# A change to a kernel

A Trainium2 kernel in raw Bass. Each change is traced through the code before it is run; then its result is given, and at the end why.

## The inputs

From the reference program:

~~~python
kernel_name = 'mk_gps_d1_gnn_r32_85af66'
~~~

The reference program's inputs, by name, type and shape:

~~~text
x: float32 [3125, 256]
src: int32 [50000]
dst: int32 [50000]
L0_gnn_W1: float32 [256, 128]
L0_gnn_b1: float32 [128]
L0_gnn_W2: float32 [128, 256]
L0_gnn_b2: float32 [256]
L0_mix_t: float32 [4]
L0_mix_w_qkv: float32 [256, 384]
L0_mix_mem_kv: float32 [2, 4, 32, 4]
L0_mix_w_out: float32 [128, 256]
L0_mix_b_out: float32 [256]
L0_mix_g_out: float32 [256]
L0_mix_g_pre: float32 [256]
L0_ffn_router_w: float32 [8, 256]
L0_ffn_w1: float32 [8, 256, 256]
L0_ffn_b1: float32 [8, 256]
L0_ffn_w2: float32 [8, 256, 256]
L0_ffn_b2: float32 [8, 256]
~~~

## The kernel

This version passes the check below. Parts that the changes do not touch are left out, as marked.

~~~python
from contextlib import ExitStack
import concourse.bass as bass
from concourse import mybir
ALU = mybir.AluOpType
ACT = mybir.ActivationFunctionType
AX = mybir.AxisListType
F32 = mybir.dt.float32
BF16 = mybir.dt.bfloat16
F16 = mybir.dt.float16
F32R = mybir.dt.float32r
I32 = mybir.dt.int32
P = 128
NODES, DIM, HID, EDGES = 3125, 256, 128, 50000
HEADS, HEAD_DIM, MEM = 4, 32, 4
EXPERTS = 8
W = 5
PT = 125
C = 5
SLOTS = C * W
WINDOWS = NODES // W
EDGE_TILES = -(-EDGES // P)
TCH = -(-EDGE_TILES // P)
TLAST = EDGE_TILES - (TCH - 1) * P
STEPS = 1024
CH = STEPS // P
KEYS = SLOTS * W
NO_NODE = 4000
NO_KEY = 1000.0
UNIT = 8
GROUP = 4
UNITS = P // UNIT
PAIR = 2
BUFFERS = 3
SPILLED = CH - BUFFERS
SECOND_ORDER = [*range(SPILLED, CH), *range(SPILLED)]
QKV = 3 * HID
assert EDGE_TILES + WINDOWS - 1 <= STEPS and SLOTS * PT == NODES
TILE_GROUPS = [(n, min(4, SLOTS - n)) for n in range(0, SLOTS, 4)]
class Steps:
    def __init__(self, eng, sem):
        self.eng, self.sem, self.n, self.base = eng, sem, 0, 0
    def did(self, ins):
        ins.then_inc(self.sem, 1)
        self.n += 1
    def wait(self):
        self.eng.wait_ge(self.sem, self.base + self.n)
    def enter(self, i, per):
        self.start, self.per, self.base = self.n, per, i * per
    def leave(self, count):
        assert self.n - self.start == self.per, (self.n - self.start, self.per)
        self.n, self.base = self.start + count * self.per, 0
def gps_layer(nc, x, src, dst, gnn_w1, gnn_b1, gnn_w2, gnn_b2, w_qkv, mem_kv, w_out, b_out, g_out,
              g_pre, router_w, moe_w1, moe_b1, moe_w2, moe_b2, out):
    ctx = ExitStack()
    with ctx:
        def sb(name, shape, dt, scope=ctx):
            return scope.enter_context(nc.sbuf_tensor(name, shape, dt))
        def sem(name):
            return ctx.enter_context(nc.semaphore(name))
        psA, psB, psC, psD = (ctx.enter_context(nc.psum_tensor(f"ps{n}", [P, 1024], F32)) for n in "ABCD")
# ... lines 61 to 74 left out
        scale = sb("scale", [P, 2], F32)
# ... lines 76 to 86 left out
        eb1 = sb("eb1", [P, 2 * EXPERTS], F32)
        comb = sb("comb", [P, SLOTS, EXPERTS], F32)
        SUMS_BYTES = (2 * CH * W * HID * 2 + W * HID * 4 + W * P * 4)
        COUNTS_BYTES = KEYS * P * 2
        HOT_BYTES = 2 * UNIT * (P + KEYS) * 2
        HS2_BYTES = SLOTS * 2 * HID * 2
        COUNTS_AT = SUMS_BYTES + HS2_BYTES + HOT_BYTES
        with ExitStack() as st:
            used = 0
            def early(name, shape, dt):
                nonlocal used
                size = {F32: 4, I32: 4, F16: 2, BF16: 2}[dt]
                for n in shape[1:]:
                    size *= n
                used += size
                return sb(name, shape, dt, st)
            def up_to(offset, name):
                nonlocal used
                assert used <= offset, (name, used, offset)
                if used < offset:
                    sb(f"before_{name}", [P, (offset - used) // 2], F16, st)
                used = offset
# ... lines 109 to 136 left out
            ctx_m = early("ctx_m", [P, P], F32)
            ctxT = early("ctxT", [P, P], F32)
            wmix = early("wmix", [P, DIM], F32)
            zinv = early("zinv", [P, 1], F32)
            wout = early("wout", [P, DIM], F32)
            qT = early("qT", [P, 2, 4 * PT], F32)
            up_to(SUMS_BYTES, "hs2")
            src_slot = early("src_slot", [P, TCH, P], F32)
            q_r = early("q_r", [P, TCH, P], F16)
            q_wt = early("q_wt", [P, TCH, P], F16)
            q_b = early("q_b", [P, TCH, P], F16)
            q_key = early("q_key", [P, TCH, P], F16)
            outside = early("outside", [P, STEPS], BF16)
            r_in = early("r_in", [P, STEPS], BF16)
            iota_s = early("iota_s", [P, STEPS], F16)
            tile_at = early("tile_at", [P, TCH, STEPS], F16)
            up_to(COUNTS_AT, "counts")
            e_dst = early("e_dst", [P, TCH, P], I32)
            e_src = early("e_src", [P, TCH, P], I32)
            dst_w = early("dst_w", [P, TCH, P], I32)
            src_w = early("src_w", [P, TCH, P], I32)
            src_c = early("src_c", [P, TCH, P], I32)
            src_d = early("src_d", [P, TCH, P], F32)
            past = early("past", [P, TCH, STEPS], F16)
            r_hot = early("r_hot", [P, W, STEPS], BF16)
            up_to(COUNTS_AT + COUNTS_BYTES, "second_counts")
            xn = early("xn", [P, SLOTS, DIM], F32)
            up_to(COUNTS_AT + 2 * COUNTS_BYTES, "qkv")
            qkv = early("qkv", [P, SLOTS, QKV + 1], F32)
            gout_all = early("gout_all", [P, DIM], F32)
            mix = qkv[:, :, HID:QKV]
        with ExitStack() as st:
            part2 = sb("part2", [P, 2, CH, W * HID], F16, st)
            post = sb("post", [P, W * HID], F32, st)
            aggT = sb("aggT", [P, W, P], F32, st)
            experts_from = st.pop_all()
            hs2 = sb("hs2", [P, SLOTS, 2, HID], F16, st)
            hot_b = sb("hot_b", [P, 2, UNIT // PAIR, P, PAIR], BF16, st)
            hot_k = sb("hot_k", [P, 2, UNIT // PAIR, KEYS, PAIR], BF16, st)
            counts = sb("counts", [P, BUFFERS, P, KEYS], F16, st)
            counts5 = counts[:, :, :, :].rearrange("p r s (a d) -> p r a d s", d=W)
        kept = nc.dram_tensor("kept_counts", [SPILLED, P, P * KEYS], F16).ap()
        with ExitStack() as st:
            w_hi = sb("w_hi", [P, 2, EXPERTS, 2, DIM], F32R, st)
            with ExitStack() as raw:
                w_raw = sb("w_raw", [P, 2, EXPERTS, 2, DIM], F32, raw)
# ... lines 183 to 247 left out
        acc_mixed = sem("acc_mixed")
        acc_xn_ok = sem("acc_xn_ok")
        hot_ready = sem("hot_ready")
        built = sem("built")
        counts_ok = sem("counts_ok")
        summed = sem("summed")
        sums_high_ok = sem("sums_high_ok")
        sums_low_ok = sem("sums_low_ok")
        tok_ok = sem("tok_ok")
        tok_added = sem("tok_added")
        token_high_ok = sem("token_high_ok")
        token_full_ok = sem("token_full_ok")
        token_low_ok = sem("token_low_ok")
# ... lines 261 to 285 left out
        hs_low_ok = sem("hs_low_ok")
# ... lines 287 to 298 left out
        HALVES = ((0, 312, 0), (311, 314, 1))
        assert HALVES[1][0] + HALVES[1][1] == W * PT
        def out_place(f, d):
            bank = (3 * f + d // 2) % 4
            at = 512 * (bank % 2) + DIM * (d % 2)
            return (psC, psD)[bank // 2][0:PT, at:at + DIM]
        TOKEN_PARTS = ((0, 0, W, psA[:, 0:W * P]), (1, 0, 3, psA[:, W * P:8 * P]), (1, 3, W, psC[:, 512:512 + 2 * P]))
        x_v = x.rearrange("(c p m) f -> p c (m f)", p=PT, m=W)
        acc_v = acc[:, :, :].rearrange("p (c m) f -> p c (m f)", m=W)
        @block.sync
        def _(sp):
            full = (TCH - 1) * P
            n_last = EDGES // P - full
            tail = EDGES - (EDGES // P) * P
            sp.wait_ge(pads, 4)
            for e_sb, e in ((e_dst, dst), (e_src, src)):
                sp.dma_start(e_sb[:, 0:TCH - 1, :], e[0:full * P].rearrange("(c p e) -> p c e", p=P, e=P)).then_inc(in_edges, 16)
                sp.dma_start(e_sb[0:n_last, TCH - 1, :], e[full * P:(full + n_last) * P].rearrange("(p e) -> p e", e=P)).then_inc(in_edges, 16)
                sp.dma_start(e_sb[n_last:n_last + 1, TCH - 1, 0:tail], e[(full + n_last) * P:EDGES].rearrange("(p e) -> p e", p=1)).then_inc(in_edges, 16)
            ends = dst[0:(EDGES // P) * P].rearrange("(t e) -> t e", e=P)[:, P - 1:P]
            sp.dma_start(prev_dst[1:P, 0:1], ends[0:P - 1, :], allow_slow_non_contiguous=True).then_inc(in_edges, 16)
            for c in range(1, TCH):
                k = P if c < TCH - 1 else TLAST
                sp.dma_start(prev_dst[0:k, c:c + 1], ends[c * P - 1:c * P - 1 + k, :],
                             allow_slow_non_contiguous=True).then_inc(in_edges, 16)
            for lo, hi in ((0, 112), (112, PT)):
                sp.dma_start(acc_v[lo:hi], x_v[lo:hi]).then_inc(in_x, 16)
            loads = [
                (wcat[:, :, 0:HID], gnn_w1.rearrange("(k p) f -> p k f", p=P)),
                (wcat[:, :, HID:HID + QKV], w_qkv.rearrange("(k p) f -> p k f", p=P)),
                (mem_k[:, :], mem_kv[0].rearrange("h d m -> (h d) m")),
                (mem_v[:, :], mem_kv[1].rearrange("h d m -> (h d) m")),
                (wout[:, :], w_out),
                (w2g[:, :], gnn_w2),
                (b1_all[:, :], gnn_b1.rearrange("(a f) -> a f", a=1).to_broadcast([P, HID])),
                (b2_all[:, :], gnn_b2.rearrange("(a f) -> a f", a=1).to_broadcast([P, DIM])),
                (bout_all[:, :], b_out.rearrange("(a f) -> a f", a=1).to_broadcast([P, DIM])),
                (gout_all[:, :], g_out.rearrange("(a f) -> a f", a=1).to_broadcast([P, DIM])),
                (gpre[:, 0:1], g_pre[0:P].rearrange("(p a) -> p a", a=1)),
                (gpre[:, 1:2], g_pre[P:DIM].rearrange("(p a) -> p a", a=1)),
                (rw_nat[:, :], router_w),
                (eb2_raw[0:EXPERTS, :], moe_b2),
                (eb2_raw[32:32 + EXPERTS, :], moe_b2),
                (eb2_raw[64:64 + EXPERTS, :], moe_b2),
                (eb1_nat[:, :], moe_b1.rearrange("e (h p) -> (e h) p", p=P)),
            ]
            for to, frm in loads:
                sp.dma_start(to, frm).then_inc(in_w, 16)
            assert len(loads) == 17
            for k in range(SPILLED):
                sp.wait_ge(counts_ok, UNITS * (k + 1))
                sp.dma_start(kept[k], counts[:, k % BUFFERS].rearrange("p s j -> p (s j)")).then_inc(kept_ok[k], 16)
            for k in range(SPILLED):
                sp.wait_ge(kept_ok[k], 16)
                sp.wait_ge(summed, CH + k + 1)
                sp.dma_start(counts[:, (SPILLED + k) % BUFFERS].rearrange("p s j -> p (s j)"),
                             kept[k]).then_inc(back_ok[k], 16)
            sp.wait_ge(summed, 2 * CH)
            for i, w, loaded in ((0, moe_w1, in_w1), (1, moe_w2, in_w2)):
                sp.dma_start(w_raw[:, i, :, :, :].rearrange("p e k f -> p (e k) f"), w.rearrange("e (k p) f -> p (e k) f", p=P)).then_inc(loaded, 16)
            out_v = out.rearrange("(c p m) f -> p c (m f)", p=PT, m=W)
            for c in range(C):
                sp.wait_ge(weighted, 4 + 3 * EXPERTS * (c + 1))
                for lo, hi in ((0, 112), (112, PT)):
                    sp.dma_start(out_v[lo:hi, c], acc_v[lo:hi, c]).then_inc(stored, 16)
            sp.wait_ge(stored, 32 * C)
        IN_W = 16 * 17
        IN_EDGES = 16 * 10
        @block.gpsimd
        def _(pool):
            pool.memset(e_dst[:, TCH - 1, :], NO_NODE).then_inc(pads, 1)
            pool.memset(e_src[:, TCH - 1, :], 0).then_inc(pads, 1)
            pool.memset(prev_dst[:, :], 0).then_inc(pads, 1)
            pool.memset(eb2_raw[:, :], 0).then_inc(pads, 1)
            kw = dict(allow_small_or_imprecise_dtypes=True)
            pool.iota(t_of[:, :], [[P, TCH]], base=0, channel_multiplier=1, **kw).then_inc(consts, 1)
            pool.iota(iota_s[:, :], [[1, STEPS]], base=0, channel_multiplier=0, **kw).then_inc(consts, 1)
            pool.iota(t_of16[:, :], [[P, TCH]], base=0, channel_multiplier=1, **kw).then_inc(consts, 1)
            pool.iota(s_of[:, :], [[P, CH]], base=0, channel_multiplier=1, **kw).then_inc(consts, 1)
            pool.iota(ident_row[:, :], [[1, P]], base=0, channel_multiplier=0, **kw).then_inc(consts, 1)
            pool.iota(ident_col[:, :], [[0, 1]], base=0, channel_multiplier=1, **kw).then_inc(consts, 1)
            pool.iota(iota_j[:, :, :], [[1, P], [0, PAIR]], base=0, channel_multiplier=0, **kw).then_inc(consts, 1)
            pool.memset(ones16[:, :], 1.0).then_inc(consts, 1)
            pool.memset(ones_row[:, :], 1.0).then_inc(consts, 1)
            for n, i in enumerate((1, 0)):
                if n:
                    pool.wait_ge(merged, 2 * C)
                    pool.memset(comb3[:], 0.0).then_inc(comb3_clear, 1)
                pool.wait_ge(w_hi_ok, n + 1)
                pool.tensor_tensor(w_lo[:, i], w_raw[:, i], w_hi[:, i].bitcast(F32), ALU.subtract).then_inc(w_lo_ok, 1)
        CONSTS = 9
        FIRST = 9
        assert FIRST + P // UNIT == SLOTS
        @block.vector
        def _(v):
# ... lines 394 to 471 left out
            def hot_unit(slot, column):
                cols = bass.ds(column, UNIT)
                for hot, n, val in ((hot_b, P, brow), (hot_k, KEYS, key)):
                    pairs = UNIT // PAIR
                    v.tensor_tensor(hot[:, slot], iota_j[:, 0:n, :].unsqueeze(1).to_broadcast([P, pairs, n, PAIR]),
                                    val[:, cols].rearrange("p (g s) -> p g s", g=pairs).unsqueeze(2).to_broadcast([P, pairs, n, PAIR]),
                                    ALU.is_equal).then_inc(hot_ready, 1)
            qv = qkv[0:PT, :, 0:HID].rearrange("p n (h d) -> p n h d", h=HEADS)
            qr = qred[0:PT, :].rearrange("p (n h) -> p n h", h=HEADS)
            def q_block(c):
                sl = slice(W * c, W * c + W)
                return qv[:, sl], qr[:, sl], qr[:, sl].unsqueeze(3).to_broadcast([PT, W, HEADS, HEAD_DIM])
            def q_softmax_end(c):
                q, r, rb = q_block(c)
                v.wait_ge(q_exp, c + 1)
                st.did(v.tensor_reduce(r, q, AX.X, ALU.add))
                st.wait()
                st.did(v.reciprocal(r, r))
                st.wait()
                v.tensor_tensor(q, q, rb, ALU.mult).then_inc(q_done, 1)
            def block_done(c):
                q, r, rb = q_block(c)
                v.wait_ge(projected_qkv_ok, W * c + W)
                h = hs[0:PT, W * c:W * c + W, :]
                v.tensor_tensor(h, h, dinv[0:PT, W * c:W * c + W].unsqueeze(2).to_broadcast([PT, W, HID]), ALU.mult).then_inc(hs_ok, 1)
                st.did(v.tensor_reduce(r, q, AX.X, ALU.max))
                st.wait()
                v.tensor_tensor(q, q, rb, ALU.subtract).then_inc(q_sub, 1)
                st.did(v.tensor_reduce(kmax_of[0:PT, c, :], qkv[0:PT, W * c:W * c + W, HID:2 * HID].rearrange("p n f -> p f n"), AX.X, ALU.max))
                v.wait_ge(hs_ok, c + 1)
                st.did(v.tensor_reduce(hs_max[0:PT, c + 1:c + 2], h.rearrange("p d f -> p (d f)"), AX.X, ALU.max, apply_absolute_value=True))
            def add_xn(c):
                a = acc[0:PT, W * c:W * c + W, :]
                v.tensor_tensor(a, a, xn[0:PT, W * c:W * c + W, :], ALU.add).then_inc(xn_free, 1)
            def add_b2(c):
                a = acc[0:PT, W * c:W * c + W, :]
                v.wait_ge(xn_free, c + 1)
                v.tensor_tensor(a, a, b2_all[0:PT, :].unsqueeze(1).to_broadcast([PT, W, DIM]), ALU.add).then_inc(acc_xn_ok, 1)
            def add_mix(c):
                m = mix[0:PT, W * c:W * c + W, :]
                for n in range(W * c, W * c + W):
                    ins = v.scalar_tensor_tensor(mix[0:PT, n, :], mix[0:PT, n, :], mnorm[0:PT, n:n + 1], gout_all[0:PT, :], ALU.mult, ALU.mult)
                    ins.then_inc(mix_scaled, 1)
                v.wait_ge(acc_xn_ok, c + 1)
                v.wait_ge(mix_scaled, W * c + W)
                a = acc[0:PT, W * c:W * c + W, :]
                v.tensor_tensor(a, a, m, ALU.add).then_inc(acc_mixed, 1)
# ... lines 519 to 569 left out
            def hs_low(c, n):
                v.wait_ge(hs_high_ok, n + 1)
                v.scalar_tensor_tensor(hs2[0:PT, bass.ds(W * c, W), 1, :], hs[0:PT, bass.ds(W * c, W), :], scale[0:PT, 0:1],
                                       hs2[0:PT, bass.ds(W * c, W), 0, :], ALU.mult, ALU.subtract).then_inc(hs_low_ok, 1)
# ... lines 574 to 599 left out
            v.wait_ge(attention_pe, 4)
            v.tensor_copy(ctxT[:], psB[:, 0:P]).then_inc(attention_dve, 1)
            v.wait_ge(router_in, 1)
            v.tensor_copy(wr[:], psD[:, 0:2 * EXPERTS].rearrange("p (k e) -> p k e", k=2)).then_inc(router_ok, 1)
# ... lines 604 to 607 left out
            v.wait_ge(attention_pe, 5)
            v.tensor_copy(wmix[:], psB[:, 256:256 + DIM]).then_inc(attention_dve, 1)
            for g, (n0, tiles) in enumerate(TILE_GROUPS):
                v.wait_ge(attended, g + 1)
# ... lines 612 to 619 left out
            v.nop().then_inc(second_ok, 2)
            v.wait_ge(norm_ok, 1)
            for c in range(C):
                add_mix(c)
            v.wait_ge(projected_h_ok, SLOTS)
            st.wait()
            def sums_low(place, chunk, nth):
                v.wait_ge(sums_high_ok, nth + 1)
                v.scalar_tensor_tensor(part2[:, 1, chunk, :], (psB, psC)[place % 2][:, 0:W * HID], 1.0 / P, part2[:, 0, chunk, :],
                                       ALU.mult, ALU.subtract).then_inc(sums_low_ok, 1)
            for layer in range(2):
                if layer == 0:
                    for k in range(CH):
                        for unit in range(UNITS * (k + 1) + 2, min(UNITS * (k + 2) + 2, UNITS * CH)):
                            v.wait_ge(built, 2 * unit - 2)
                            hot_unit(unit % 2, UNIT * unit)
                        sums_low(k, k, k)
                else:
                    for i, k in enumerate(SECOND_ORDER):
                        sums_low(i, k, CH + i)
                post_v = post[0:PT, :].rearrange("p (d f) -> p d f", d=W)
                if layer == 0:
                    for c in range(C):
                        v.wait_ge(hs_ok, c + (C + 1))
                        dv = dinv[0:PT, W * c:W * c + W].unsqueeze(2).to_broadcast([PT, W, HID])
                        v.wait_ge(merged, c + 1)
# ... lines 646 to 651 left out
                        st.wait()
                        v.scalar_tensor_tensor(hs[0:PT, bass.ds(W * c, W), :], post_v, 0.0, dv, ALU.max, ALU.mult).then_inc(hs_ok, 1)
                        v.wait_ge(hs_ok, c + (C + 2))
                        st.did(v.tensor_reduce(hs_max[0:PT, bass.ds(c + 1, 1)], hs[0:PT, bass.ds(W * c, W), :].rearrange("p d f -> p (d f)"),
# ... lines 656 to 661 left out
            def token_low(c):
                v.wait_ge(token_high_ok, c + 1)
                cols = slice(W * PT * c, W * PT * (c + 1))
                v.tensor_tensor(tokT_lo[:, :, cols], tokT[:], tokT_hi[:, :, cols].bitcast(F32), ALU.subtract).then_inc(token_low_ok, 1)
# ... lines 666 to 744 left out
            def add_bias2(g, n0, tiles):
                v.wait_ge(bias2_in, g + 1)
                a = acc[0:PT, bass.ds(n0, tiles), :]
                v.tensor_tensor(a, a, (psC, psD)[g % 2][0:PT, 0:DIM * tiles].rearrange("p (t f) -> p t f", f=DIM), ALU.add).then_inc(bias2_ok, 1)
# ... lines 749 to 752 left out
            def take(base, c, f):
                v.wait_ge(down, base + (f + 3))
                v.wait_ge(weighted, 3 * base + (3 * f + 4))
                for d in range(W):
                    a = acc[0:PT, bass.ds(W * c + d, 1), :].rearrange("p a f -> p (a f)")
                    cw = comb[0:PT, bass.ds(W * c + d, 1), f:f + 1].rearrange("p a e -> p (a e)")
                    y = v.scalar_tensor_tensor(a, out_place(f, d), cw, a, ALU.mult, ALU.add)
                    if d % 2 or d == W - 1:
                        y.then_inc(weighted, 1)
# ... lines 762 to 774 left out
        def _(pe):
# ... lines 776 to 804 left out
            def transposes(n):
                pe.wait_ge(xn_ok, n + 1)
                if n >= 2:
                    pe.wait_ge(xn_transposed_ok, n - 1)
                for k in range(2):
                    m = pe.transpose(psB[:, 512 * (n % 2) + P * k:512 * (n % 2) + P * k + PT], xn[0:PT, n, P * k:P * k + P], ident[0:PT, 0:PT])
                m.then_inc(xn_transposed, 1)
            def project(n):
                if n == 0:
                    pe.wait_ge(wcat_ok, 2)
                pe.wait_ge(xn_transposed_ok, n + 1)
                if n >= 2:
                    pe.wait_ge(projected_h_ok, n - 1)
                    pe.wait_ge(projected_qkv_ok, n - 1)
                for k in range(2):
                    m = pe.matmul(psC[0:PT, 512 * (n % 2):512 * (n % 2) + 512], xnT[:, n % 2, k, :], wcat[:, k, :], start=(k == 0), stop=(k == 1))
                m.then_inc(projected, 1)
            def build(g, j, slot, ps):
                if j % 2 == 0:
                    pe.wait_ge(hot_ready, g + 2)
                    if g >= 4:
                        pe.wait_ge(counts_ok, g // 2 - 1)
                bank = 512 * (j % 2)
                for q in range(GROUP):
                    m = pe.matmul(ps[:, bank + KEYS * q:bank + KEYS * q + KEYS], hot_b[:, slot, (GROUP * (j % 2) + q) // PAIR, :, q % PAIR],
                                  hot_k[:, slot, (GROUP * (j % 2) + q) // PAIR, :, q % PAIR],
                                  start=True, stop=True)
                m.then_inc(built, 1)
# ... lines 833 to 843 left out
            def spread_scale(layer):
                pe.wait_ge(max_ok, layer + 1)
                pe.transpose(psD[0:1, 768:768 + PT], hs_max[0:PT, 0:1], ident[0:PT, 0:PT]).then_inc(max_in, 1)
                pe.wait_ge(pow_ok, layer + 1)
                pe.matmul(psD[:, 896:898], ones_row[:, :], top_hs[:, 2:4], start=True, stop=True).then_inc(pow_in, 1)
            pe.wait_ge(attention_dve, 1)
            pe.wait_ge(counts_ok, UNITS)
            pe.transpose(psA[:, 0:PT], kmax[0:PT, :], ident[0:PT, 0:PT]).then_inc(attention_pe, 1)
            pe.wait_ge(attention_dve, 3)
            pe.wait_ge(projected_qkv_ok, SLOTS)
            pe.transpose(psB[0:MEM, 0:P], mem_k[:], ident[:, :])
            pe.transpose(psB[0:MEM, 256:256 + P], mem_v[:], ident[:, :])
            pe.matmul(psA[:, 256:256 + P], kmax_mat[:], ident[:, :], start=True, stop=True).then_inc(attention_pe, 1)
            spread_scale(0)
            pe.wait_ge(attention_dve, 9)
# ... lines 859 to 862 left out
            pe.wait_ge(k_exp, C + 1)
            pe.matmul(psB[:, 512:512 + P + 1], memkT[:], memvT[:], start=False, stop=True).then_inc(attention_pe, 1)
            pe.wait_ge(attention_dve, 13)
            pe.transpose(psB[:, 0:P], ctx_m[:], ident[:, :]).then_inc(attention_pe, 1)
            pe.wait_ge(attention_dve, 14)
            pe.matmul(psB[:, 256:256 + DIM], ctxT[:], wout[:], start=True, stop=True).then_inc(attention_pe, 1)
            pe.wait_ge(q_done, C)
            def q_transposes(g):
                if g >= 2:
                    pe.wait_ge(q_transposed_ok, g - 1)
                n0, tiles = TILE_GROUPS[g]
                for t in range(tiles):
                    m = pe.transpose(psD[:, 512 * (g % 2) + PT * t:512 * (g % 2) + PT * t + PT], qkv[0:PT, n0 + t, 0:HID], ident[0:PT, 0:PT])
                m.then_inc(q_transposed, 1)
# ... lines 877 to 886 left out
                pe.wait_ge(q_transposed_ok, g + 1)
                if g >= 2:
                    pe.wait_ge(attended_ok, g - 1)
                for t in range(tiles):
                    m = pe.matmul((psC, psB)[g % 2][0:PT, DIM * t:DIM * t + DIM], qT[:, g % 2, PT * t:PT * t + PT], wmix[:], start=True, stop=True)
                m.then_inc(attended, 1)
            def add_slot(buf, par, a, start):
                ca = counts5[0:PT, buf, a, :, :]
                ha = hs2[0:PT, a, :, :]
                for d in range(W):
                    for part in range(2):
                        m = pe.matmul((psB, psC)[par][:, HID * d:HID * d + HID], ca[:, d, :], ha[:, part, :],
                                      start=start and part == 0 and d % 4 == 0, stop=part == 1, skip_group_check=True)
                return m
            def merge(c, used, ps=psD):
                pe.wait_ge(merge_used, used)
                for lo, hi in ((0, 512), (512, W * HID)):
                    for k in range(CH):
                        for part in range(2):
                            m = pe.matmul(ps[0:PT, lo:hi], sel[:, k, bass.ds(PT * c, PT)], part2[:, part, k, lo:hi],
                                          start=(k == 0 and part == 0), stop=(k == CH - 1 and part == 1))
                m.then_inc(merged, 1)
            pe.nop().then_inc(down, 2)
            pe.wait_ge(consts, 9)
            pe.nop().then_inc(second_in, 1)
            pe.wait_ge(attended_ok, len(TILE_GROUPS))
            for layer in range(2):
                if layer == 0:
                    for k in range(CH):
                        pe.wait_ge(counts_ok, UNITS * (k + 1))
                        if k >= 2:
                            pe.wait_ge(sums_low_ok, k - 1)
                        pe.wait_ge(hs_low_ok, 1)
                        add_slot(k % BUFFERS, k % 2, 0, True)
                        due = 1
                        for j in range(2 * UNITS if k < CH - 1 else 0):
                            g = 2 * UNITS * (k + 1) + j
                            build(g, j, j // 2 % 2, (psA, psD)[j // 2 % 2])
                            while 2 * UNITS * due < (SLOTS - 3) * (j + 1):
                                if k == 0 and due % W == 0:
                                    pe.wait_ge(hs_low_ok, due // W + 1)
                                add_slot(k % BUFFERS, k % 2, due, False)
                                due += 1
                        for a in range(due, SLOTS):
                            m = add_slot(k % BUFFERS, k % 2, a, False)
                        m.then_inc(summed, 1)
                    pe.wait_ge(sums_low_ok, CH)
                    pe.wait_ge(counts_ok, UNITS * CH)
                    for c in range(C):
                        merge(c, max(c, 1), (psD, psA)[c % 2])
                else:
                    spread_scale(layer)
                    for i, k in enumerate(SECOND_ORDER):
                        if i >= BUFFERS:
                            pe.wait_ge(back_ok[k], 16)
                        pe.wait_ge(sums_low_ok, CH + i - 1)
                        for a in range(SLOTS):
                            if i == 0 and a % W == 0:
                                pe.wait_ge(hs_low_ok, C + a // W + 1)
                            m = add_slot((SPILLED + i) % BUFFERS, i % 2, a, a == 0)
                        m.then_inc(summed, 1)
                    pe.wait_ge(sums_low_ok, 2 * CH - 1)
            def merge_transposed(c):
                if c:
                    pe.wait_ge(second_sums_ok, 2 * c)
                for d in range(W):
                    o = psD[:, PT * d:PT * d + PT] if d < 4 else psD[:, 512:512 + PT]
                    for part in range(2):
                        pe.matmul(o, hs2[0:PT, W * c + d, part, :], diag[0:PT, 0:PT], start=part == 0, stop=False)
                    for k in SECOND_ORDER:
                        if k == SECOND_ORDER[-1] and c == 0 and d == 0:
                            pe.wait_ge(sums_low_ok, 2 * CH)
                        for part in range(2):
                            m = pe.matmul(o, part2[:, part, k, HID * d:HID * d + HID], sel[:, k, PT * c:PT * c + PT],
                                          start=False, stop=(k == SECOND_ORDER[-1] and part == 1))
                m.then_inc(merged, 1)
            def times_w2(c):
                pe.wait_ge(second_sums_ok, 2 * c + 2)
                pe.wait_ge(second_ok, 2 * c + 2)
                for d in range(W):
                    o = psB[0:PT, DIM * d:DIM * d + DIM] if d < 4 else psC[0:PT, 0:DIM]
                    m = pe.matmul(o, aggT[:, d, 0:PT], w2g[:], start=True, stop=True)
                m.then_inc(second_in, 1)
            def token_transposes(c):
                pe.wait_ge(tok_ok, c + 1)
                pe.wait_ge(token_full_ok, 3 * c + 3)
                for j in range(2 * W):
                    o = psA[:, P * j:P * j + PT] if j < 8 else psC[:, 512 + P * (j - 8):512 + P * (j - 8) + PT]
                    m = pe.transpose(o, tok[0:PT, j % W, P * (j // W):P * (j // W) + P], ident[0:PT, 0:PT])
                m.then_inc(tok_transposed, 1)
            THREE = ((0, 0), (0, 1), (1, 0))
            def logits(c):
                pe.wait_ge(token_full_ok, 3 * c + 6)
                for d in range(W):
                    out_cols = psC[0:PT, bass.ds(768 + EXPERTS * W * c + EXPERTS * d, EXPERTS)]
                    for k in range(2):
                        m = pe.matmul(out_cols, tokT[:, k, PT * d:PT * d + PT], wr[:, k, :], start=(k == 0), stop=(k == 1))
                m.then_inc(logit_in, 1)
# ... lines 985 to 996 left out
            def comb_transposes(g, tiles):
                if g == 0:
                    pe.wait_ge(comb3_ok, 1)
                if g >= 2:
                    pe.wait_ge(comb_transposed_ok, g - 1)
                for t in range(tiles):
                    m = pe.transpose(psA[0:96, 512 * (g % 2) + PT * t:512 * (g % 2) + PT * t + PT], comb3[0:PT, 4 * g + t, :], ident[0:PT, 0:PT])
                m.then_inc(comb_transposed, 1)
            def bias2(g, tiles):
                pe.wait_ge(comb_transposed_ok, g + 1)
                if g >= 2:
                    pe.wait_ge(bias2_ok, g - 1)
                for t in range(tiles):
                    m = pe.matmul((psC, psD)[g % 2][0:PT, DIM * t:DIM * t + DIM], combT[:, g % 2, PT * t:PT * t + PT], eb2[:], start=True, stop=True)
                m.then_inc(bias2_in, 1)
# ... lines 1012 to 1016 left out
            def up(E, c, e):
                for h in range(2):
                    pe.wait_ge(hidden_ok, 2 * E + (h + 3))
                    for n, (at, size, _) in enumerate(HALVES):
                        for i, (a, b) in enumerate(THREE):
                            for k in range(2):
                                m = pe.matmul((psA, psB)[h][:, 512 * n:512 * n + size], (w_hi, w_lo)[a][:, 0, e, k, P * h:P * h + P],
                                              (tokT_hi, tokT_lo)[b][:, k, bass.ds(W * PT * c + at, size)],
                                              start=(i == 0 and k == 0), stop=(i == 2 and k == 1))
                    m.then_inc(upped, 1)
# ... lines 1027 to 1046 left out
        def _(act):
# ... lines 1048 to 1053 left out
            def xn_copy(n):
                act.wait_ge(xn_transposed, n + 1)
                if n >= 2:
                    act.wait_ge(projected, n - 1)
                act.copy(xnT[:, n % 2, :, :], psB[:, 512 * (n % 2):512 * (n % 2) + 256].rearrange("p (k q) -> p k q", k=2)[:, :, 0:PT]).then_inc(xn_transposed_ok, 1)
            def q_exponential(c):
                act.wait_ge(q_sub, c + 1)
                act.activation(qkv[0:PT, W * c:W * c + W, 0:HID], qkv[0:PT, W * c:W * c + W, 0:HID], ACT.Exp).then_inc(q_exp, 1)
            def take_counts(unit):
                k, u = unit // UNITS, unit % UNITS
                if u == 0 and k == 2:
                    act.wait_ge(acc_mixed, C)
                if u == 0 and k >= BUFFERS:
                    act.wait_ge(summed, k - BUFFERS + 1)
                    act.wait_ge(kept_ok[k - BUFFERS], 16)
                act.wait_ge(built, 2 * unit + 2)
                act.copy(counts[:, k % BUFFERS, UNIT * u:UNIT * u + UNIT, :].rearrange("p (h s) j -> p h (s j)", h=2),
                         (psA, psD)[unit % 2][:, :].rearrange("p (h x) -> p h x", h=2)[:, :, 0:GROUP * KEYS]).then_inc(counts_ok, 1)
            xn_copy(0)
            for n in range(SLOTS):
                if n + 1 < SLOTS:
                    xn_copy(n + 1)
                act.wait_ge(projected, n + 1)
                act.copy(hs[0:PT, n, :], psC[0:PT, 512 * (n % 2):512 * (n % 2) + HID]).then_inc(projected_h_ok, 1)
                act.activation(qkv[0:PT, n, 0:QKV], psC[0:PT, 512 * (n % 2) + HID:512 * (n % 2) + 512], ACT.Copy,
                               scale=xnorm[0:PT, n:n + 1]).then_inc(projected_qkv_ok, 1)
                if n == FIRST - 4:
                    act.wait_ge(degree_ok, 1)
# ... lines 1082 to 1093 left out
            def hs_high(layer):
                act.wait_ge(scale_ok, layer + 1)
                with act.Fori(0, C) as c:
                    act.activation(hs2[0:PT, bass.ds(W * c, W), 0, :], hs[0:PT, bass.ds(W * c, W), :], ACT.Copy, scale=scale[0:PT, 0:1]).then_inc(hs_high_ok, 1)
            hs_high(0)
            def squares(g):
                act.wait_ge(attended_ok, g + 1)
                for n in range(4 * g, min(4 * g + 4, SLOTS)):
                    sa.did(act.activation(xn[0:PT, n, :], mix[0:PT, n, :], ACT.Square, accum_out=small[0:PT, 2, n:n + 1]))
            act.wait_ge(xn_free, C)
            for g, (n0, tiles) in enumerate(TILE_GROUPS):
                act.wait_ge(q_transposed, g + 1)
                if g >= 2:
                    act.wait_ge(attended, g - 1)
                act.copy(qT[:, g % 2, 0:PT * tiles], psD[:, 512 * (g % 2):512 * (g % 2) + PT * tiles]).then_inc(q_transposed_ok, 1)
                if g >= 2:
                    squares(g - 2)
# ... lines 1111 to 1113 left out
            act.activation(small[0:PT, 3, :], small[0:PT, 2, :], ACT.Sqrt).then_inc(attended_norm_ok, 1)
            act.nop().then_inc(hidden_ok, 4)
            act.nop().then_inc(token_full_ok, 3)
            act.preload_act_table(ACT.Copy)
            act.wait_ge(acc_xn_ok, C)
            for layer in range(2):
                def sums_high(place, chunk, nth):
                    act.wait_ge(summed, nth + 1)
                    act.activation(part2[:, 0, chunk, :], (psB, psC)[place % 2][:, 0:W * HID], ACT.Copy, scale=1.0 / P).then_inc(sums_high_ok, 1)
                if layer == 0:
                    for k in range(CH):
                        for unit in range(UNITS * (k + 1), min(UNITS * (k + 2), UNITS * CH)):
                            take_counts(unit)
                        sums_high(k, k, k)
                    hs_high(1)
                else:
                    act.wait_ge(merged, C)
                    for i, k in enumerate(SECOND_ORDER):
                        sums_high(i, k, CH + i)
            def agg_copy(c):
                act.wait_ge(merged, C + c + 1)
                act.wait_ge(second_in, c + 1)
                act.copy(aggT[:, 0:4, 0:PT], psD[:, 0:4 * PT].rearrange("p (d q) -> p d q", d=4)).then_inc(second_sums_ok, 1)
                act.copy(aggT[:, 4, 0:PT], psD[:, 512:512 + PT]).then_inc(second_sums_ok, 1)
            def std(c):
                act.wait_ge(var_ok, c + 2)
                act.activation(small[0:PT, 3, 0:W], small[0:PT, 2, 0:W], ACT.Sqrt).then_inc(std_ok, 1)
            def token_high(c):
                act.wait_ge(tok_transposed, c + 1)
                if c:
                    act.wait_ge(logit_in, c)
                    act.wait_ge(token_low_ok, c)
                for k, d0, d1, ps in TOKEN_PARTS:
                    act.copy(tokT[:, k, PT * d0:PT * d1].rearrange("p (d q) -> p d q", q=PT),
                             ps.rearrange("p (d q) -> p d q", q=P)[:, :, 0:PT]).then_inc(token_full_ok, 1)
                act.wait_ge(token_full_ok, 3 * c + 6)
                act.copy(tokT_hi[:, :, W * PT * c:W * PT * (c + 1)], tokT[:]).then_inc(token_high_ok, 1)
            def weights_high(i):
                act.wait_ge((in_w1, in_w2)[i], 16)
                act.copy(w_hi[:, i], w_raw[:, i]).then_inc(w_hi_ok, 1)
            agg_copy(0)
            for c in range(C):
# ... lines 1156 to 1168 left out
            for g in range(7):
                size = PT * (4 if g < 6 else 1)
                act.wait_ge(comb_transposed, g + 1)
                if g >= 2:
                    act.wait_ge(bias2_in, g - 1)
                act.copy(combT[:, g % 2, 0:size], psA[0:96, 512 * (g % 2):512 * (g % 2) + size]).then_inc(comb_transposed_ok, 1)
            act.preload_act_table(ACT.Gelu)
            act.wait_ge(router_ok, 2)
# ... lines 1177 to 1190 left out
_INS = ['x', 'src', 'dst', 'L0_gnn_W1', 'L0_gnn_b1', 'L0_gnn_W2', 'L0_gnn_b2', 'L0_mix_w_qkv', 'L0_mix_mem_kv', 'L0_mix_w_out',
        'L0_mix_b_out', 'L0_mix_g_out', 'L0_mix_g_pre', 'L0_ffn_router_w', 'L0_ffn_w1', 'L0_ffn_b1', 'L0_ffn_w2', 'L0_ffn_b2']
_OUTS = [((NODES, DIM), 'float32')]
def kernel(**inputs):
# ... lines 1195 to 1200 left out
    for name in _INS:
        a = _np.ascontiguousarray(inputs[name])
        arrays[f"in_{name}_dram"] = a
        args.append(nc.dram_tensor(f"in_{name}_dram", a.shape, _mybir.dt.from_np(a.dtype), kind="ExternalInput").ap())
    for i, (shape, dtype) in enumerate(_OUTS):
        dt = _mybir.dt.from_np(_np.dtype(dtype))
        args.append(nc.dram_tensor(f"out_{i}_dram", shape, dt, kind="ExternalOutput").ap())
# ... lines 1208 to 1212 left out
~~~

## The check

Each version is built for the chip and then run in the instruction-level simulator with its race detector on. The run must end, and the outputs must be finite and agree with the reference within bounds. A version can fail by a data race, a semaphore race, a deadlock, NaN or inf, wrong values, a read of memory that it has not written, or a refusal by the build. The simulator fills memory that was never written with NaN and refuses most reads of bytes that still belong to an earlier tile.

## Change 1, to the kernel above

~~~diff
--- before.py
+++ after.py
@@ -33,6 +33,8 @@
 BUFFERS = 3
 SPILLED = CH - BUFFERS
 SECOND_ORDER = [*range(SPILLED, CH), *range(SPILLED)]
+SUM_GROUPS = ((0, 1), (2, 3), (4,))
+SG = len(SUM_GROUPS)
 QKV = 3 * HID
 assert EDGE_TILES + WINDOWS - 1 <= STEPS and SLOTS * PT == NODES
 TILE_GROUPS = [(n, min(4, SLOTS - n)) for n in range(0, SLOTS, 4)]
@@ -90,7 +92,7 @@
         COUNTS_BYTES = KEYS * P * 2
         HOT_BYTES = 2 * UNIT * (P + KEYS) * 2
         HS2_BYTES = SLOTS * 2 * HID * 2
-        COUNTS_AT = SUMS_BYTES + HS2_BYTES + HOT_BYTES
+        COUNTS_AT = SUMS_BYTES + HS2_BYTES + HOT_BYTES + 2 * 2 * HID * 4
         with ExitStack() as st:
             used = 0
             def early(name, shape, dt):
@@ -140,6 +142,7 @@
             zinv = early("zinv", [P, 1], F32)
             wout = early("wout", [P, DIM], F32)
             qT = early("qT", [P, 2, 4 * PT], F32)
+            gout_all = early("gout_all", [P, DIM], F32)
             up_to(SUMS_BYTES, "hs2")
             src_slot = early("src_slot", [P, TCH, P], F32)
             q_r = early("q_r", [P, TCH, P], F16)
@@ -163,7 +166,6 @@
             xn = early("xn", [P, SLOTS, DIM], F32)
             up_to(COUNTS_AT + 2 * COUNTS_BYTES, "qkv")
             qkv = early("qkv", [P, SLOTS, QKV + 1], F32)
-            gout_all = early("gout_all", [P, DIM], F32)
             mix = qkv[:, :, HID:QKV]
         with ExitStack() as st:
             part2 = sb("part2", [P, 2, CH, W * HID], F16, st)
@@ -173,6 +175,7 @@
             hs2 = sb("hs2", [P, SLOTS, 2, HID], F16, st)
             hot_b = sb("hot_b", [P, 2, UNIT // PAIR, P, PAIR], BF16, st)
             hot_k = sb("hot_k", [P, 2, UNIT // PAIR, KEYS, PAIR], BF16, st)
+            sum_both = sb("sum_both", [P, 2, 2 * HID], F32, st)
             counts = sb("counts", [P, BUFFERS, P, KEYS], F16, st)
             counts5 = counts[:, :, :, :].rearrange("p r s (a d) -> p r a d s", d=W)
         kept = nc.dram_tensor("kept_counts", [SPILLED, P, P * KEYS], F16).ap()
@@ -251,6 +254,8 @@
         built = sem("built")
         counts_ok = sem("counts_ok")
         summed = sem("summed")
+        sums_out = sem("sums_out")
+        sums_added = sem("sums_added")
         sums_high_ok = sem("sums_high_ok")
         sums_low_ok = sem("sums_low_ok")
         tok_ok = sem("tok_ok")
@@ -305,6 +310,14 @@
         TOKEN_PARTS = ((0, 0, W, psA[:, 0:W * P]), (1, 0, 3, psA[:, W * P:8 * P]), (1, 3, W, psC[:, 512:512 + 2 * P]))
         x_v = x.rearrange("(c p m) f -> p c (m f)", p=PT, m=W)
         acc_v = acc[:, :, :].rearrange("p (c m) f -> p c (m f)", m=W)
+        def sum_bank(g, d):
+            return (psB[:, 0:512], psB[:, 512:1024], psC[:, 0:512])[g][:, 2 * HID * (d % 2):2 * HID * (d % 2) + 2 * HID]
+        def sum_part(part, k, g):
+            return part2[:, part, k, 2 * HID * g:2 * HID * g + HID * len(SUM_GROUPS[g])]
+        def sum_parts(g):
+            return (psB[:, 0:512], psB[:, 512:1024], psC[:, 0:2 * HID])[g].rearrange("p (d q f) -> p d q f", q=2, f=HID)
+        def sum_place(k, g):
+            return sum_both[:, (SG * k + g) % 2, 0:HID * len(SUM_GROUPS[g])]
         @block.sync
         def _(sp):
             full = (TCH - 1) * P
@@ -350,10 +363,10 @@
                 sp.dma_start(kept[k], counts[:, k % BUFFERS].rearrange("p s j -> p (s j)")).then_inc(kept_ok[k], 16)
             for k in range(SPILLED):
                 sp.wait_ge(kept_ok[k], 16)
-                sp.wait_ge(summed, CH + k + 1)
+                sp.wait_ge(summed, SG * (CH + k + 1))
                 sp.dma_start(counts[:, (SPILLED + k) % BUFFERS].rearrange("p s j -> p (s j)"),
                              kept[k]).then_inc(back_ok[k], 16)
-            sp.wait_ge(summed, 2 * CH)
+            sp.wait_ge(summed, SG * 2 * CH)
             for i, w, loaded in ((0, moe_w1, in_w1), (1, moe_w2, in_w2)):
                 sp.dma_start(w_raw[:, i, :, :, :].rearrange("p e k f -> p (e k) f"), w.rearrange("e (k p) f -> p (e k) f", p=P)).then_inc(loaded, 16)
             out_v = out.rearrange("(c p m) f -> p c (m f)", p=PT, m=W)
@@ -623,20 +636,45 @@
                 add_mix(c)
             v.wait_ge(projected_h_ok, SLOTS)
             st.wait()
-            def sums_low(place, chunk, nth):
-                v.wait_ge(sums_high_ok, nth + 1)
-                v.scalar_tensor_tensor(part2[:, 1, chunk, :], (psB, psC)[place % 2][:, 0:W * HID], 1.0 / P, part2[:, 0, chunk, :],
+            def sums_add(nth, g):
+                v.wait_ge(sums_out, SG * nth + g + 1)
+                to = sum_place(nth, g).rearrange("p (d f) -> p d f", f=HID)
+                v.tensor_tensor(to, sum_parts(g)[:, :, 0, :], to, ALU.add).then_inc(sums_added, 1)
+            def sums_low(chunk, nth, g):
+                v.wait_ge(sums_high_ok, SG * nth + g + 1)
+                v.scalar_tensor_tensor(sum_part(1, chunk, g), sum_place(nth, g), 1.0 / P, sum_part(0, chunk, g),
                                        ALU.mult, ALU.subtract).then_inc(sums_low_ok, 1)
             for layer in range(2):
                 if layer == 0:
+                    due = {UNITS // 2 - 1: 0, UNITS - 3: 1}
                     for k in range(CH):
-                        for unit in range(UNITS * (k + 1) + 2, min(UNITS * (k + 2) + 2, UNITS * CH)):
-                            v.wait_ge(built, 2 * unit - 2)
-                            hot_unit(unit % 2, UNIT * unit)
-                        sums_low(k, k, k)
+                        for r in range(UNITS if k < CH - 1 else 0):
+                            unit = UNITS * (k + 1) + 2 + r
+                            if unit < UNITS * CH:
+                                v.wait_ge(built, 2 * unit - 2)
+                                hot_unit(unit % 2, UNIT * unit)
+                            if r in due:
+                                g = due[r]
+                                if g:
+                                    sums_low(k, k, g - 1)
+                                elif k:
+                                    sums_low(k - 1, k - 1, SG - 1)
+                                sums_add(k, g)
+                        if k == CH - 1:
+                            sums_low(k - 1, k - 1, SG - 1)
+                            for g in range(SG - 1):
+                                sums_add(k, g)
+                                sums_low(k, k, g)
+                            sums_add(k, SG - 1)
+                            sums_low(k, k, SG - 1)
+                        else:
+                            sums_low(k, k, SG - 2)
+                            sums_add(k, SG - 1)
                 else:
                     for i, k in enumerate(SECOND_ORDER):
-                        sums_low(i, k, CH + i)
+                        for g in range(SG):
+                            sums_add(CH + i, g)
+                            sums_low(k, CH + i, g)
                 post_v = post[0:PT, :].rearrange("p (d f) -> p d f", d=W)
                 if layer == 0:
                     for c in range(C):
@@ -890,14 +928,18 @@
                 for t in range(tiles):
                     m = pe.matmul((psC, psB)[g % 2][0:PT, DIM * t:DIM * t + DIM], qT[:, g % 2, PT * t:PT * t + PT], wmix[:], start=True, stop=True)
                 m.then_inc(attended, 1)
-            def add_slot(buf, par, a, start):
-                ca = counts5[0:PT, buf, a, :, :]
-                ha = hs2[0:PT, a, :, :]
-                for d in range(W):
-                    for part in range(2):
-                        m = pe.matmul((psB, psC)[par][:, HID * d:HID * d + HID], ca[:, d, :], ha[:, part, :],
-                                      start=start and part == 0 and d % 4 == 0, stop=part == 1, skip_group_check=True)
-                return m
+            SUM_LIST = [(g, a, d) for g, ds in enumerate(SUM_GROUPS) for a in range(SLOTS) for d in ds]
+            def add_sum(buf, i, nth):
+                g, a, d = SUM_LIST[i]
+                first, last = d == SUM_GROUPS[g][0], d == SUM_GROUPS[g][-1]
+                if a == 0 and first and nth:
+                    pe.wait_ge(sums_added, SG * (nth - 1) + g + 1)
+                if nth % CH == 0 and g == 0 and first and a % W == 0:
+                    pe.wait_ge(hs_low_ok, C * (nth // CH) + a // W + 1)
+                m = pe.matmul(sum_bank(g, d), counts5[0:PT, buf, a, d, :], hs2[0:PT, a, :, :].rearrange("p q f -> p (q f)"),
+                              start=a == 0 and first, stop=a == SLOTS - 1, skip_group_check=True)
+                if a == SLOTS - 1 and last:
+                    m.then_inc(summed, 1)
             def merge(c, used, ps=psD):
                 pe.wait_ge(merge_used, used)
                 for lo, hi in ((0, 512), (512, W * HID)):
@@ -914,23 +956,16 @@
                 if layer == 0:
                     for k in range(CH):
                         pe.wait_ge(counts_ok, UNITS * (k + 1))
-                        if k >= 2:
-                            pe.wait_ge(sums_low_ok, k - 1)
-                        pe.wait_ge(hs_low_ok, 1)
-                        add_slot(k % BUFFERS, k % 2, 0, True)
-                        due = 1
+                        due = 0
                         for j in range(2 * UNITS if k < CH - 1 else 0):
                             g = 2 * UNITS * (k + 1) + j
                             build(g, j, j // 2 % 2, (psA, psD)[j // 2 % 2])
-                            while 2 * UNITS * due < (SLOTS - 3) * (j + 1):
-                                if k == 0 and due % W == 0:
-                                    pe.wait_ge(hs_low_ok, due // W + 1)
-                                add_slot(k % BUFFERS, k % 2, due, False)
+                            while 2 * UNITS * due < (len(SUM_LIST) - 6) * (j + 1):
+                                add_sum(k % BUFFERS, due, k)
                                 due += 1
-                        for a in range(due, SLOTS):
-                            m = add_slot(k % BUFFERS, k % 2, a, False)
-                        m.then_inc(summed, 1)
-                    pe.wait_ge(sums_low_ok, CH)
+                        for i in range(due, len(SUM_LIST)):
+                            add_sum(k % BUFFERS, i, k)
+                    pe.wait_ge(sums_low_ok, SG * CH)
                     pe.wait_ge(counts_ok, UNITS * CH)
                     for c in range(C):
                         merge(c, max(c, 1), (psD, psA)[c % 2])
@@ -939,13 +974,9 @@
                     for i, k in enumerate(SECOND_ORDER):
                         if i >= BUFFERS:
                             pe.wait_ge(back_ok[k], 16)
-                        pe.wait_ge(sums_low_ok, CH + i - 1)
-                        for a in range(SLOTS):
-                            if i == 0 and a % W == 0:
-                                pe.wait_ge(hs_low_ok, C + a // W + 1)
-                            m = add_slot((SPILLED + i) % BUFFERS, i % 2, a, a == 0)
-                        m.then_inc(summed, 1)
-                    pe.wait_ge(sums_low_ok, 2 * CH - 1)
+                        for n in range(len(SUM_LIST)):
+                            add_sum((SPILLED + i) % BUFFERS, n, CH + i)
+                    pe.wait_ge(sums_low_ok, SG * (2 * CH - 1))
             def merge_transposed(c):
                 if c:
                     pe.wait_ge(second_sums_ok, 2 * c)
@@ -955,7 +986,7 @@
                         pe.matmul(o, hs2[0:PT, W * c + d, part, :], diag[0:PT, 0:PT], start=part == 0, stop=False)
                     for k in SECOND_ORDER:
                         if k == SECOND_ORDER[-1] and c == 0 and d == 0:
-                            pe.wait_ge(sums_low_ok, 2 * CH)
+                            pe.wait_ge(sums_low_ok, SG * 2 * CH)
                         for part in range(2):
                             m = pe.matmul(o, part2[:, part, k, HID * d:HID * d + HID], sel[:, k, PT * c:PT * c + PT],
                                           start=False, stop=(k == SECOND_ORDER[-1] and part == 1))
@@ -1064,7 +1095,7 @@
                 if u == 0 and k == 2:
                     act.wait_ge(acc_mixed, C)
                 if u == 0 and k >= BUFFERS:
-                    act.wait_ge(summed, k - BUFFERS + 1)
+                    act.wait_ge(summed, SG * (k - BUFFERS + 1))
                     act.wait_ge(kept_ok[k - BUFFERS], 16)
                 act.wait_ge(built, 2 * unit + 2)
                 act.copy(counts[:, k % BUFFERS, UNIT * u:UNIT * u + UNIT, :].rearrange("p (h s) j -> p h (s j)", h=2),
@@ -1117,19 +1148,28 @@
             act.preload_act_table(ACT.Copy)
             act.wait_ge(acc_xn_ok, C)
             for layer in range(2):
-                def sums_high(place, chunk, nth):
-                    act.wait_ge(summed, nth + 1)
-                    act.activation(part2[:, 0, chunk, :], (psB, psC)[place % 2][:, 0:W * HID], ACT.Copy, scale=1.0 / P).then_inc(sums_high_ok, 1)
+                def sums_high(chunk, nth, g):
+                    if SG * nth + g >= 2:
+                        act.wait_ge(sums_low_ok, SG * nth + g - 1)
+                    act.wait_ge(summed, SG * nth + g + 1)
+                    act.copy(sum_place(nth, g).rearrange("p (d f) -> p d f", f=HID), sum_parts(g)[:, :, 1, :]).then_inc(sums_out, 1)
+                    act.wait_ge(sums_added, SG * nth + g + 1)
+                    act.activation(sum_part(0, chunk, g), sum_place(nth, g), ACT.Copy, scale=1.0 / P).then_inc(sums_high_ok, 1)
                 if layer == 0:
+                    due = {UNITS // 2 - 1: 0, UNITS - 3: 1}
                     for k in range(CH):
-                        for unit in range(UNITS * (k + 1), min(UNITS * (k + 2), UNITS * CH)):
-                            take_counts(unit)
-                        sums_high(k, k, k)
+                        for r in range(UNITS if k < CH - 1 else 0):
+                            take_counts(UNITS * (k + 1) + r)
+                            if r in due:
+                                sums_high(k, k, due[r])
+                        for g in range(SG - 1 if k < CH - 1 else 0, SG):
+                            sums_high(k, k, g)
                     hs_high(1)
                 else:
                     act.wait_ge(merged, C)
                     for i, k in enumerate(SECOND_ORDER):
-                        sums_high(i, k, CH + i)
+                        for g in range(SG):
+                            sums_high(k, CH + i, g)
             def agg_copy(c):
                 act.wait_ge(merged, C + c + 1)
                 act.wait_ge(second_in, c + 1)
~~~

### Trace

1. The hunks, in order.
 - `SUM_GROUPS`/`SG`: d split as (0,1), (2,3), (4,), so SG = 3.
 - `COUNTS_AT` grows by 2048 bytes.
 - `gout_all` moves to the region below `SUMS_BYTES`.
 - `sum_both` is new, between `hot_k` and `counts`.
 - Semaphores `sums_out` and `sums_added` are new.
 - Helpers: `sum_bank`, `sum_part`, `sum_parts`, `sum_place`.
 - Sync: `summed` thresholds times 3.
 - Vector: `sums_add` is new, `sums_low` is per group, with a new interleave.
 - PE: `add_slot` becomes `add_sum`, N = 256, hi and lo side by side in psB banks 0 and 1 and psC bank 0.
 - PE waits on `sums_low_ok` are scaled or dropped.
 - ACT: `take_counts` threshold and a new `sums_high`.

2. Layout. KEYS = 125, CH = 8, TCH = 4, UNITS = 16. `SUMS_BYTES` = 20480 + 2560 + 2560 = 25600. `hs2` is 12800 and the hot tiles 8096, ending at 46496. `sum_both` takes 2·256·4 = 2048, to 48544 = the new `COUNTS_AT`. So `counts` and the early tiles shift together. Early tiles by the kernel's own `used` counter, from 25600: `src_slot` 2048, four q tiles 4096, three step tiles 6144, `tile_at` 8192, ending at 46080. `sum_both` therefore lies wholly in padding; no early tile shares it. By the same counter the early peak moves from 150020 to 151044, only 1 KiB of growth; the grand total cannot be formed.

3. Does moved `gout_all` get overwritten while still needed? It now shares bytes with `part2`, `post` or `aggT`. Its printed reader is `add_mix`; vector waits `mix_scaled` at 5c+5 for every c before the sums loop. The first `part2` write is ACT's activation after `sums_added >= 1`, which follows those waits. `post` and `aggT` come later still. Its fit below 25600 depends on left-out lines 109 to 136; the printed `up_to` would assert.

4. Does later `w_hi` (25600 to 58368) hit `sum_both`? `agg_copy(0)` makes ACT wait `merged >= C+1`; PE reaches that only after `sums_low_ok >= 48`, so every `sum_both` access is over before any ACT instruction placed after it. `w_raw` is loaded at 58368 to 91136, inside `counts` only, after `summed >= 48`.

5. Accumulation. For g = 0: a = 0, d = 0 issues `start`, columns 0 to 255 of psB bank 0; d = 1 writes 256 to 511 without it. The Trainium skill's PSUM page says `first_mm` clears the bits of the whole bank over the written quadrants, so d = 1 finds clear bits and overwrites. Slots 1 to 24 add. No second start falls in the bank until the next chunk. Outputs are 256 fp32, within a bank. K is 125, and the `hs2` rows flatten q and f contiguously to 256 columns.

6. Who frees a bank? PE at a = 0 waits `sums_added >= 3(nth-1)+g+1`. Vector increments that after `sums_out`, hence after ACT's copy too. Chunk 1, g = 2 waits 3; chunk 8, g = 0 waits 22. ACT reads, then vector, on one bank, separated by `sums_out`; ACT's next copy follows `sums_added`. No bank has two engines at once. The dropped `sums_low_ok` waits guarded PSUM reuse, which this replaces. First use is behind `attended_ok` for all seven groups, as is psC.

7. `sum_both` reuse, with m = 3·nth+g and slot m%2. ACT at m ≥ 2 waits `sums_low_ok >= m-1`, meaning lows 0 to m-2 are finished; low m-2 itself waited for ACT's activation m-2. Vector's low m reads what vector wrote, after `sums_high_ok` m+1, which follows ACT's wait on `sums_added`. That is a real semaphore wait, needed because the Vector page warns that the DRAIN does not make same-engine reads after writes safe. Low order is (k,0), (k,1), then (k,2) in the next trip at r = 7; at k = 7, (6,2) comes first. Counts stay in m order.

8. Does the interleave deadlock? `due` is {7: 0, 13: 1}. PE issues item 49 when 32·49 = 1568 < 119(j+1), at j = 13; ACT needs that after unit r = 7 (j = 15). PE at j = 18 needs counts through r = 7, taken before ACT's `sums_high(k,0)`. Hot unit U+9 is produced by vector at r = 7 before its `sums_add`. At j = 20 PE needs hot U+10 and count U+8, both after the sums; vector needs built U+7, `sums_out` and, for k ≥ 1, the `sums_high_ok` that ACT raised in the trip before. PE at j = 15 has supplied everything.

9. Group 1: item 99 needs 3168 < 119(j+1), j = 26. ACT stops after unit 13 (j = 27). PE at j = 30 needs hot U+15, made by vector at r = 13 before `sums_add(k,1)`, and counts through U+13, taken. For k = 6, r = 13 gives unit 127; r = 14 is skipped. Six items, 119 to 124, follow the loop, then `summed` 3k+3. Vector's r = 15 needs built through U+15, which PE reaches unaided. The last trip, k = 7: ACT m = 23 waits lows at 22, (7,0), issued by vector before add (7,1). No cycle exists.

10. Semaphore scaling. `take_counts` for k = 3 waits `summed >= 3`, chunk 0 whole. Sync's reload k waits 3(8+k+1). The merge waits 24. Layer 1 waits 45 before `merge_transposed`, and 48 before the last chunk in `SECOND_ORDER`. `hs_low_ok` is waited for at g = 0, a%5 = 0: 1 to 5, then 6 to 10; later groups follow in PE order. ACT's layer 1 `part2` rewrite waits `merged >= C`.

11. Operands. ACT copies PSUM to SBUF as [128, nd, 128] on both sides, nd = 1 for g = 2. Vector's add has one PSUM input and writes fp32 in place on matching elements; `sums_low` is SBUF only. All start at partition 0. Arithmetic is unchanged apart from the order of the hi and lo fp32 sums, so values stay close.

12. Weighing: the riskiest new access is vector's in-place add into the two-slot `sum_both`, with ACT refilling a slot; `act.wait_ge(sums_low_ok, SG * nth + g - 1)` closes it. The remaining doubt is space in the left-out early lines. A pass is expected.

Verdict before the run: it passes the check (chance of passing: 86 in 100).

### Result

The version passed the check. It also gave the right result on a Trainium2 chip.

## Why change 1 passed

A near version read memory that it had not written, or went out of bounds:

~~~text
RuntimeError: Attempt to read data for sbuf tensor gout_all (id: 77) accessed memory that's potentially conflicting with
  - hs2 (line 59, 
~~~

From that version to this one:

~~~diff
--- before.py
+++ after.py
@@ -143,4 +143,5 @@
             wout = early("wout", [P, DIM], F32)
             qT = early("qT", [P, 2, 4 * PT], F32)
+            gout_all = early("gout_all", [P, DIM], F32)
             up_to(SUMS_BYTES, "hs2")
             src_slot = early("src_slot", [P, TCH, P], F32)
@@ -152,5 +153,4 @@
             r_in = early("r_in", [P, STEPS], BF16)
             iota_s = early("iota_s", [P, STEPS], F16)
-            gout_all = early("gout_all", [P, DIM], F32)
             tile_at = early("tile_at", [P, TCH, STEPS], F16)
             up_to(COUNTS_AT, "counts")
~~~

In this version `gout_all` stands before `up_to(SUMS_BYTES, "hs2")`, in the region later taken by `part2`, `post` and `aggT`. Its printed reader is `add_mix`. The first `part2` write is ACT's activation behind `act.wait_ge(sums_added, SG * nth + g + 1)`. Vector raises `sums_added` only after its `add_mix` loop, whose last `v.wait_ge(mix_scaled, W * c + W)` asks for 25, so all 25 reads have finished.

The near version put `gout_all` after `iota_s`. By the kernel's `used` counter the tiles before it take 2048 + 4096 + 6144 from 25600, which puts it at 37888 to 38912. `hs2` holds 25600 to 38400. So it shares bytes with `hs2` slot 24 and, past 38400, with `hot_b`.

ACT runs `hs_high(0)`, which writes `hs2`, ahead of the square root that raises `attended_norm_ok`; vector's `add_mix` comes behind `v.wait_ge(norm_ok, 1)`. The link between those two semaphores is left out, so that order is likely. The message names both `gout_all` and `hs2`, which fits.

The rule is the check's, as the message applies it: most reads of bytes that conflict with another tile are refused, and this read of `gout_all` was. The chip run of this version gave the right result; no chip run of the near version is shown.

The trace in hindsight. The forecast was right. Step 3 decided it: it found the new neighbours of `gout_all` and closed them with `mix_scaled` and `sums_added`. Step 2's map supplies the 25600 boundary. Step 12 ranked the two-slot `sum_both` as riskiest; its wait does hold, but the near run shows the moved `gout_all` was also a place to break. Recounted, the early tiles by the `used` counter: 46496, 48544, 46080, 151044; j = 13 and j = 26; 119 to 124; 22, 24, 45, 48. Steps 2 and 3 left the space below 25600 and the grand total to unprinted lines; the build's acceptance settles both. Step 4 rested on `w_hi` starting at 25600, with its writer's place partly left out.

To carry over. When a tile moves into memory reused by later tiles, compute its byte range and check that its last read finishes before the first write of each tile laid over it; moving it across one `up_to` boundary changes which tile that is.
